# A change to a kernel

A Trainium2 kernel in raw Bass. Each change is traced through the code before it is run; then its result is given, and at the end why.

## The inputs

From the reference program:

~~~python
kernel_name = 'mk_gnn_preln_d2_gnn_r8_460af6'
~~~

The reference program's inputs, by name, type and shape:

~~~text
x: float32 [1250, 512]
src: int32 [21250]
dst: int32 [21250]
node_vec1: float32 [1250, 1]
L0_gnn_f_w1: float32 [64, 16]
L0_gnn_f_b1: float32 [16]
L0_gnn_f_w2: float32 [16, 16]
L0_gnn_f_b2: float32 [16]
L0_gnn_s1_w: float32 [4, 16, 512]
L0_gnn_s1_b: float32 [4, 512]
L0_gnn_b1_w: float32 [4, 16, 512]
L0_gnn_b1_b: float32 [4, 512]
L0_gnn_wq: float32 [4, 512, 512]
L0_gnn_bq: float32 [4, 512]
L0_gnn_wk: float32 [4, 512, 512]
L0_gnn_bk: float32 [4, 512]
L0_gnn_wv: float32 [4, 512, 512]
L0_gnn_bv: float32 [4, 512]
L0_gnn_wo: float32 [4, 512, 512]
L0_gnn_bo: float32 [4, 512]
L0_gnn_s2_w: float32 [4, 16, 512]
L0_gnn_s2_b: float32 [4, 512]
L0_gnn_b2_w: float32 [4, 16, 512]
L0_gnn_b2_b: float32 [4, 512]
L0_gnn_m_w1: float32 [4, 512, 512]
L0_gnn_m_b1: float32 [4, 512]
L0_gnn_m_w2: float32 [4, 512, 512]
L0_gnn_m_b2: float32 [4, 512]
L1_gnn_W1: float32 [512, 512]
L1_gnn_b1: float32 [512]
L1_gnn_W2: float32 [512, 512]
L1_gnn_b2: float32 [512]
~~~

## The kernel

This version passes the check below. Parts that the changes do not touch are left out, as marked.

~~~python
from contextlib import ExitStack
import concourse.bass as bass
from concourse import mybir
ALU = mybir.AluOpType
ACT = mybir.ActivationFunctionType
F32 = mybir.dt.float32
F32R = mybir.dt.float32r
F16 = mybir.dt.float16
BF16 = mybir.dt.bfloat16
I32 = mybir.dt.int32
AX_X = mybir.AxisListType.X
N = 1250
D = 512
E = 21250
L = 4
# ... lines 16 to 19 left out
T = 125
NT = N // T
W = 2 * T
NC = NT // 2
KD = D // 128
# ... lines 25 to 30 left out
SCALE = DH ** -0.5
# ... lines 32 to 35 left out
COLS = [(0, 512), (512, 1024), (1024, N)]
PIECES = [(0, 4), (4, 8), (8, NT)]
AHEAD = 2
AHEAD_OF = "sb y yT yTp zC v_e ct ct_t ct_e bst_out bdone ttr Te zB k_e Tp cnt_out q_st qg wa vt".split()
LOW_ROWS = 112
def build(nc, x, src, dst, node_vec1, f_w1, f_b1, f_w2, f_b2, s1_w, s1_b, b1_w, b1_b, wq, bq, wk, bk, wv, bv,
          wo, bo, s2_w, s2_b, b2_w, b2_b, m_w1, m_b1, m_w2, m_b2, g_W1, g_b1, g_W2, g_b2, out):
    counts_dram = nc.dram_tensor("counts_scratch", [N, N], F32, kind="Internal").ap()
    q_dram = nc.dram_tensor("q_scratch", [NC, 128, KD * W], F32, kind="Internal").ap()
    bias_dram = nc.dram_tensor("edge_bias_scratch", [N, N], F32, kind="Internal").ap()
    with ExitStack() as ctx:
        at = [(nc.sbuf_base + 31) // 32 * 32]
        def place(name, shape, dt, where):
            return nc.alloc_sbuf_tensor_at(name, shape, dt, offset=where)
# ... lines 50 to 59 left out
        def sem(name):
            return ctx.enter_context(nc.semaphore(name))
        z = sb("z", [T, NT, D])
        r_kv = region(2 * 4 * KD * N + 2 * 4 * NT * D)
# ... lines 64 to 67 left out
        xn = pbuf[:, 0:2 * D].rearrange("p (u d) -> p u d", u=2)
        y = pbuf[:, 2 * D:4 * D].rearrange("p (u d) -> p u d", u=2)
        r_pt = region(2 * 2 * 4 * NT * W + 2 * 4 * N)
        PT = place("PT", [T, 2, 2, NT, W], F32R, r_pt)
        wa = place("wa", [128, 3, 2, KD, D], F32R, r_pt)
        WV, WK, WQ = (wa[:, i] for i in range(3))
        r_bt = r_pt + 2 * 2 * 4 * NT * W
# ... lines 75 to 89 left out
        yT = place("yT", [128, 2, KD, W], F32R, r_qg)
# ... lines 91 to 93 left out
        ident = sb("ident", [128, 128])
        cols = sb("cols", [128, 3 * L * KD + KD])
# ... lines 96 to 99 left out
        mv = sb("mv", [T, 2, 2])
        lnv = sb("lnv", [T, 2])
        r0 = sb("r0", [T, 2])
        nt_a = sb("nt_a", [T, 2])
        nt_b = sb("nt_b", [T, 2])
        nt_c = sb("nt_c", [T, 2])
        rstd = sb("rstd", [T, 2])
        ztmp = sb("ztmp", [T, 2, D])
# ... lines 108 to 111 left out
        deg = sb("deg", [T, NT])
        dis = sb("dis", [T, NT])
        dis0 = sb("dis0", [T, NT])
        dis_a = sb("dis_a", [T, NT])
        dis_b = sb("dis_b", [T, NT])
        def packer(start, end):
            cur = [start]
            def pack(name, shape, dt=F32):
                here = cur[0]
                n = 1
                for k in shape[1:]:
                    n *= k
                cur[0] += (n * (2 if dt in (F16, BF16) else 4) + 31) // 32 * 32
                assert cur[0] <= end + 31, (name, cur[0] - start)
# ... lines 126 to 141 stand in the diff
        h1T = early("h1T", [C, N])
        oh_src = early("oh_src", [T, 2 * TRIO, N], BF16)
        oh_dst = early("oh_dst", [T, 2 * TRIO, T + 1], BF16)
        iota16 = early("iota16", [T, N], F16)
        iota_i = early("iota_i", [T, N], I32)
        zeros16 = early("zeros16", [T, D], BF16)
# ... lines 148 to 179 left out
        ps = ctx.enter_context(nc.psum_tensor("ps", [128, 8, 512], F32))
        psf = ps[:, :, :].rearrange("p b n -> p (b n)")
# ... lines 182 to 186 left out
        ps_q = ps[:, 6:8, :]
# ... lines 188 to 190 left out
        for name in ("x_ld edge_ld small_ld brow_ld ident consts edge_f edge_t edgeT brow_t cols emb_u emb_r emb_f emb emb_h "
                     "h1 cond_mm condT rm rel cand cand_t red red_t tab prefix tabi onehot0 onehot1 oh_used0 oh_used1 ct_mm ct ct_t ct_e "
                     "i_st bln bmask bdone bst_out cnt_out condS0 condS lnhi lnS onesr "
                     "bn stats lnv r0 nw xn sb ysc y yTp yT condc condc_used "
# ... lines 195 to 201 stand in the diff
            return ((0, LOW_ROWS), (LOW_ROWS, T))
        def settled(eng):
            eng.sem_inc(s["settled"], 1)
        @block.sync
        def _(sp):
            def move(to, of, name):
                for a, b in ((0, LOW_ROWS), (LOW_ROWS, T)):
                    sp.dma_start(to[a:b], of[a:b]).then_inc(s[name], 16)
# ... lines 210 to 213 left out
            sp.dma_start(nb[:, :], node_vec1.rearrange("n a -> a n").to_broadcast([2 * NFREQ, N])).then_inc(s["small_ld"], 16)
# ... lines 215 to 218 left out
            for i, b in enumerate((bq, bk, m_b1)):
                sp.dma_start(brow[i * L * KD:(i + 1) * L * KD, :], b.rearrange("l (k p) -> (l k) p", p=128)).then_inc(s["brow_ld"], 16)
            sp.dma_start(brow[3 * L * KD:3 * L * KD + KD, :], g_b1.rearrange("(k p) -> k p", p=128)).then_inc(s["brow_ld"], 16)
            for t in range(NT):
                move(z[:, t, :], x[t * T:(t + 1) * T, :], "x_ld")
            def load_w(slot, w, name):
                sp.dma_start(slot, w.rearrange("(k p) n -> p k n", p=128)).then_inc(s[name], 16)
# ... lines 226 to 240 left out
            def load_o(l):
                load_w(WO, lay(wo, l), "ldO")
                sp.dma_start(bob[:, :], row(bo, l).to_broadcast([T, D])).then_inc(s["ldO"], 16)
            def load_m(l):
                load_w(wm[:, 1], lay(m_w1, l), "ldM")
                load_w(wm[:, 2], lay(m_w2, l), "ldM")
                sp.dma_start(b2b[:, :], row(m_b2, l).to_broadcast([T, D])).then_inc(s["ldM"], 16)
# ... lines 248 to 258 left out
            by_tile = [d.rearrange("(a p) m -> p a m", p=T) for d in (counts_dram, bias_dram)]
            with sp.Fori(0, NT) as t:
                sp.wait_ge(s["ct_e"], AHEAD + 3 * (t + 1))
                move(by_tile[0][:, :, bass.ds(t * T, T)], cblk, "cnt_out")
                sp.wait_ge(s["bdone"], AHEAD + t + 1)
                move(by_tile[1][:, :, bass.ds(t * T, T)], blk_bias, "bst_out")
            sp.wait_ge(s["bst_out"], AHEAD + 32 * NT)
# ... lines 266 to 274 stand in the diff
                    sp.dma_start(q_view(c), qc_flat).then_inc(s["q_st"], 16)
                sp.wait_ge(s["q_mm"], KD * NC * (l + 1))
                settled(sp)
                for u in range(2):
                    load_bias(0, u)
                sp.wait_ge(s["q_st"], AHEAD + 16 * NC * (l + 1))
                settled(sp)
                sp.dma_start(qc_flat, q_view(0)).then_inc(s["q_ld"], 16)
                sp.wait_ge(s["lnS"], 2 * l + 1)
                settled(sp)
                load_ln(l, s2_w, s2_b, b2_w, b2_b)
                with sp.Fori(0, NC - 1) as g:
                    G = l * NC + g
                    sp.wait_ge(s["qg"], AHEAD + H * (G + 1))
                    sp.dma_start(qc_flat, q_view(g + 1)).then_inc(s["q_ld"], 16)
                    for u in range(2):
                        sp.wait_ge(s["ttr"], AHEAD + (UNITS * G + UNITS - 1 + u))
                        load_bias(g + 1, u)
                sp.wait_ge(s["lnS"], 2 * l + 2)
                settled(sp)
                if not last:
                    load_ln(l + 1, s1_w, s1_b, b1_w, b1_b)
                sp.wait_ge(s["PV"], H * NC * (l + 1))
                settled(sp)
                if not last:
                    load_attn(l + 1, wa_raw)
# ... lines 301 to 326 stand in the diff
            sp.wait_ge(s["g_out"], 32 * NT)
        @block.gpsimd
        def _(pool):
# ... lines 330 to 334 left out
            g.memset(ident[:, :], 0.0).then_inc(s["ident"], 1)
            pool.wait_ge(s["ident"], 1)
            g.affine_select(out=ident[:, :], in_=ident[:, :], compare_op=ALU.not_equal, fill=1.0, base=0,
                            pattern=[[-1, 128]], channel_multiplier=1).then_inc(s["ident"], 1)
            g.iota(iota_i[:, :], pattern=[[1, N]], base=0, channel_multiplier=0).then_inc(s["consts"], 1)
# ... lines 340 to 394 left out
            def cond_chunk(f, c):
                pool.wait_ge(s["sb"], AHEAD + f)
                settled(pool)
                g.tensor_copy(condc[:, :], condS[:, bass.ds(c * W, W)].bitcast(F32)).then_inc(s["condc"], 1)
# ... lines 399 to 401 left out
            def q_head(G, h):
# ... lines 403 to 407 left out
                g.tensor_tensor(qg[:, 1, h, :], qc[:, h, :], qg[:, 0, h, :].bitcast(F32), ALU.subtract).then_inc(s["qg"], 1)
            def v_split(l, c):
                for u in range(2):
# ... lines 411 to 415 left out
                    g.tensor_copy(vh, ztmp[:, u, :]).then_inc(s["vhi"], 1)
                    pool.wait_ge(s["vhi"], i + 1)
                    g.tensor_tensor(vl, ztmp[:, u, :], vh.bitcast(F32), ALU.subtract).then_inc(s["v_e"], 1)
            def attn_bias(l):
                pool.wait_ge(s["ldO"], 32 * (l + 1))
                pool.wait_ge(s["xn"], 2 * NC * l + NC)
                settled(pool)
                for i in range(NT):
                    g.tensor_tensor(z[:, i, :], z[:, i, :], bob[:, :], ALU.add).then_inc(s["zb"], 1)
            def mlp_bias(l, c):
                pool.wait_ge(s["ldM"], 48 * (l + 1))
                pool.wait_ge(s["xn"], 2 * NC * l + NC + c + 1)
# ... lines 428 to 433 stand in the diff
                    settled(pool)
                    g.tensor_tensor(hT[:, 1, j, :], qc[:, j, :], hT[:, 0, j, :].bitcast(F32), ALU.subtract).then_inc(s["h_e"], 1)
            def layer(l, last):
                with pool.Fori(0, NC - 1) as c:
                    cond_chunk(2 * NC * l + c + 1, c + 1)
                    v_split(l, c)
                pool.wait_ge(s["v_mm"], NC * (l + 1))
                settled(pool)
                q_head(l * NC, 0)
                v_split(l, NC - 1)
                for h in range(1, H):
                    q_head(l * NC, h)
                attn_bias(l)
                with pool.Fori(0, NC - 1) as g_:
                    G = l * NC + g_
                    for h in range(H):
                        pool.wait_ge(s["S"], UNITS * G + 2 * h + 2)
                        q_head(G + 1, h)
# ... lines 452 to 463 stand in the diff
                    split_ln(2 * l + 2)
                    cond_chunk(2 * NC * (l + 1), 0)
            pool.wait_ge(s["cnt_out"], AHEAD + 32 * NT)
            pool.wait_ge(s["bst_out"], AHEAD + 32 * NT)
# ... lines 468 to 474 stand in the diff
            sc = nc.scalar
            act.wait_ge(s["emb_f"], 1)
            sc.activation(embT[:, :], phr[:, :], ACT.Sin, scale=6.2831850).then_inc(s["emb"], 1)
# ... lines 478 to 480 left out
            sc.activation(h1T[:, :], psf[0:C, ACC[1]:ACC[1] + N], ACT.Silu, bias=fb[:, 0:1]).then_inc(s["h1"], 1)
            sc.preload_act_table_set("natural_log_exp_and_others")
            act.wait_ge(s["cond_mm"], 3)
            for a, b in COLS:
                sc.activation(condT[0:C, a:b], psf[0:C, ACC[1] + a:ACC[1] + b], ACT.Identity, bias=fb[:, 1:2]).then_inc(s["condT"], 1)
            def count_out(t):
# ... lines 487 to 489 left out
                sc.activation(ct[t % 2], psf[0:T, ACC[t % 2]:ACC[t % 2] + N], ACT.Copy, accum_out=deg[:, t:t + 1]).then_inc(s["ct"], 1)
            def blocks_out(t):
                act.wait_ge(s["cnt_out"], AHEAD + 32 * t)
                if t > 0:
                    act.wait_ge(s["bmask"], t)
                for p, (a, b) in enumerate(PIECES):
                    act.wait_ge(s["ct_t"], AHEAD + (t * 3 + p + 1))
                    sc.activation(cblk[:, a:b, :], ps_q[0:T, p % 2, 0:(b - a) * T].rearrange("p (t n) -> p t n", n=T),
                                  ACT.Copy).then_inc(s["ct_e"], 1)
                act.wait_ge(s["ct_e"], AHEAD + 3 * (t + 1))
                act.wait_ge(s["bdone"], AHEAD + t)
                sc.activation(blk_ln[:, :, :], cblk[:, :, :], ACT.Ln, bias=ln_at[:, :]).then_inc(s["bln"], 1)
                sc.activation(blk_mask[:, :, :], cblk[:, :, :], ACT.Relu, bias=big[:, :], scale=-BIG).then_inc(s["bmask"], 1)
            def split_wa_hi():
                act.wait_ge(s["ldA"], 64)
                for i in range(3):
                    sc.activation(wa[:, i, 0], wm[:, i], ACT.Copy).then_inc(s["wa_hi"], 1)
            def node_relu():
                act.wait_ge(s["i_st"], 2)
                sc.activation(dis_a[:, :], mv_all[:, :, 1], ACT.Ln, bias=eps[:, :]).then_inc(s["i_st"], 1)
                act.wait_ge(s["i_st"], 3)
                sc.activation(dis0[:, :], dis_a[:, :], ACT.Exp, scale=-0.5).then_inc(s["i_st"], 1)
                act.wait_ge(s["i_st"], 9)
                for t in range(NT):
                    sc.activation(z[:, t, :], z[:, t, :], ACT.Relu, bias=dis_b[:, t:t + 1], scale=dis[:, t:t + 1]).then_inc(s["z0"], 1)
# ... lines 515 to 521 left out
            def rsqrt0(f):
                act.wait_ge(s["stats"], f + 1)
# ... lines 524 to 530 stand in the diff
                                  ACT.Copy).then_inc(s["yThi"], 1)
            def q_out(l, c):
                act.wait_ge(s["q_st"], AHEAD + 16 * (l * NC + c))
                act.wait_ge(s["qg"], AHEAD + H * NC * l)
                for j in range(KD):
                    act.wait_ge(s["q_mm"], KD * (l * NC + c) + (j | 1) + 1)
                    sc.activation(qc[:, j, :], ps_q[:, j // 2, (j % 2) * W:(j % 2 + 1) * W], ACT.Identity,
                                  bias=cols[:, bass.ds(l * KD + j, 1)], scale=SCALE).then_inc(s["q_e"], 1)
            def k_out(l, c):
                for j in range(KD):
                    act.wait_ge(s["k_mm"], KD * (l * NC + c) + (j | 1) + 1)
                    sc.activation(kT[:, 0, j, bass.ds(c * W, W)], ps_yT[:, j // 2, (j % 2) * W:(j % 2 + 1) * W], ACT.Identity,
                                  bias=cols[:, bass.ds(l * KD + (L * KD + j), 1)]).then_inc(s["khi"], 1)
            def h_out(l, c):
                for j in range(KD):
                    act.wait_ge(s["h_mm"], KD * (l * NC + c) + (j | 1) + 1)
                    for o, name in ((hT[:, 0, j, :], "hhi"), (qc[:, j, :], "hraw")):
                        sc.activation(o, ps_q[:, j // 2, (j % 2) * W:(j % 2 + 1) * W], ACT.Relu,
                                      bias=cols[:, bass.ds(2 * L * KD + l * KD + j, 1)]).then_inc(s[name], 1)
            def split_m(l):
                act.wait_ge(s["ldM"], 48 * (l + 1))
                act.wait_ge(s["PV"], H * NC * (l + 1))
                for i in range(2):
                    sc.activation(wmS[:, i, 0], wm[:, 1 + i], ACT.Copy).then_inc(s["wm_hi"], 1)
# ... lines 555 to 559 left out
            def turn_out(U, h, u):
                for i, (a, b) in enumerate(PIECES):
                    act.wait_ge(s["Tp"], AHEAD + 3 * U + i + 1)
                    sc.activation(PT[:, h % 2, 0, a:b, u * T:(u + 1) * T],
                                  ps_T[0:T, i, 0:(b - a) * T].rearrange("p (t n) -> p t n", n=T), ACT.Copy).then_inc(s["Thi"], 1)
            def attn_out(G, h):
                act.wait_ge(s["PV"], H * G + h + 1)
                sc.activation(outTg[:, h, :], ps_q[:, h % 2, 0:W], ACT.Copy).then_inc(s["oT"], 1)
# ... lines 568 to 576 left out
            def attn_rest(G, last, norm=None):
                for k in range(2, UNITS):
                    unit(G, k, last)
                    if last and k == UNITS - 1:
# ... lines 581 to 587 stand in the diff
                    rsqrt0(f + c + 1)
                    q_out(l, c)
                    k_out(l, c)
# ... lines 591 to 596 stand in the diff
                with act.Fori(0, NC - 1) as g_:
                    attn_rest(l * NC + g_, False)
                    attn_first(l * NC + g_ + 1, True)
                f2 = 2 * NC * l + NC
# ... lines 601 to 626 stand in the diff
            dve.wait_ge(s["edge_ld"], 16 * 4)
            for i, r in ((0, 128), (1, EC - 128), (2, 128), (3, EC - 128)):
# ... lines 629 to 632 left out
            v.tensor_scalar(freq[:, :], freq_i[:, :], 1.0 / 16, None, ALU.mult).then_inc(s["prefix"], 1)
# ... lines 634 to 708 left out
                v.tensor_copy(cols[:, L * KD:], ps[:, 6, L * KD:3 * L * KD + KD]).then_inc(s["cols"], 1)
# ... lines 710 to 732 left out
                v.tensor_tensor(wa[:, i, 1], wm[:, i], wa[:, i, 0].bitcast(F32), ALU.subtract).then_inc(s["wa"], 1)
# ... lines 734 to 738 left out
            def cond_split():
# ... lines 740 to 744 left out
                v.tensor_tensor(condS[64:64 + C + 1, :], condT[:, :], condS[0:C + 1, :].bitcast(F32), ALU.subtract).then_inc(s["condS"], 1)
# ... lines 746 to 759 left out
            def front_stats(f, c):
                for u in range(2):
                    e = v.bn_stats(stats[:, u, :], tile_of(c, u))
                e.then_inc(s["bn"], 1)
                dve.wait_ge(s["bn"], f + 1)
                settled(dve)
                for u in range(2):
                    e = v.bn_aggr(mv[:, u, :], stats[:, u, :])
                e.then_inc(s["stats"], 1)
            def tile_of(c, u):
# ... lines 770 to 775 stand in the diff
                                       op1=ALU.mult).then_inc(s["nw"], 1)
                dve.wait_ge(s["nw"], 4 * f + 1)
                v.tensor_tensor(nt_b[:, :], nt_a[:, :], r0[:, :], ALU.mult).then_inc(s["nw"], 1)
                dve.wait_ge(s["nw"], 4 * f + 2)
                v.tensor_scalar(nt_c[:, :], nt_b[:, :], -0.5, 1.5, ALU.mult, ALU.add).then_inc(s["nw"], 1)
# ... lines 781 to 789 stand in the diff
                dve.wait_ge(s["yTp"], AHEAD + 2 * f)
                for u in range(2):
                    e = v.scalar_tensor_tensor(out=y[:, u, :], in0=ps_sb[:, u, 0, :], scalar=1.0, in1=xn[:, u, :],
                                               op0=ALU.add, op1=ALU.mult)
                e.then_inc(s["ysc"], 1)
                dve.wait_ge(s["ysc"], f + 1)
# ... lines 796 to 802 stand in the diff
                                    yT[:, 0, 2 * a:2 * a + 2].bitcast(F32).rearrange("p k n -> p (k n)"),
                                    ALU.subtract).then_inc(s["yT"], 1)
            def split_m(l, i):
                dve.wait_ge(s["wm_hi"], 2 * l + i + 1)
                v.tensor_tensor(wmS[:, i, 1], wm[:, 1 + i], wmS[:, i, 0].bitcast(F32), ALU.subtract).then_inc(s["wmS"], 1)
            def k_out(l, c):
                for j in range(KD):
                    dve.wait_ge(s["khi"], KD * (l * NC + c) + (j | 1) + 1)
                    v.scalar_tensor_tensor(out=kT[:, 1, j, bass.ds(c * W, W)], in0=ps_yT[:, j // 2, (j % 2) * W:(j % 2 + 1) * W],
                                           scalar=cols[:, bass.ds(l * KD + (L * KD + j), 1)],
                                           in1=kT[:, 0, j, bass.ds(c * W, W)].bitcast(F32), op0=ALU.add,
                                           op1=ALU.subtract).then_inc(s["k_e"], 1)
            def v_out(l, c):
# ... lines 816 to 818 left out
                for u in range(2):
                    v.tensor_tensor(ztmp[:, u, :], ps_q[0:T, u, :], bvb[:, :], ALU.add).then_inc(s["vt"], 1)
            def score_max(G, U, u, first):
# ... lines 822 to 826 left out
                v.tensor_tensor_reduce(out=P[:, u, :], in0=ps_S, in1=bt[:, u, :], scale=-1.0, scalar=FLOOR,
                                       op0=ALU.add, op1=ALU.min, accum_out=nmx[:, u:u + 1]).then_inc(s["ttr"], 1)
# ... lines 829 to 835 left out
            def turn_low(U, h, u):
                for i, (a, b) in enumerate(PIECES):
                    dve.wait_ge(s["Thi"], 3 * U + i + 1)
                    o = PT[:, h % 2, :, a:b, u * T:(u + 1) * T]
                    v.tensor_tensor(o[:, 1], ps_T[0:T, i, 0:(b - a) * T].rearrange("p (t n) -> p t n", n=T),
                                    o[:, 0].bitcast(F32), ALU.subtract).then_inc(s["Te"], 1)
            def attn_add(l, g_):
                G = l * NC + g_
                for u in range(2):
                    dve.wait_ge(s["zb"], 2 * G + u + 1)
                    dve.wait_ge(s["wo_mm"], 2 * G + u + 1)
                    v.tensor_tensor(tile_of(g_, u), ps_q[0:T, u, :], tile_of(g_, u), ALU.add).then_inc(s["zB"], 1)
            def mlp_add(l, c):
                a = l * NC + c
                for u in range(2):
                    dve.wait_ge(s["zm"], 2 * a + u + 1)
                    dve.wait_ge(s["o_mm"], 2 * a + u + 1)
                    v.tensor_tensor(tile_of(c, u), ps_q[0:T, u, :], tile_of(c, u), ALU.add).then_inc(s["zC"], 1)
# ... lines 854 to 867 left out
            def attn_rest(l, g_, last):
                for k in range(2, UNITS):
# ... lines 870 to 883 stand in the diff
                settled(dve)
                with dve.Fori(0, NC - 1) as c:
                    front_stats(f + c + 1, c + 1)
                    front_norm(f + c + 1, c + 1)
                    k_out(l, c)
                    front_mod(f + c + 1)
                    v_out(l, c)
# ... lines 891 to 896 stand in the diff
                    normalise(UNITS * NC * l + u, u)
                attn_first(l, 0, False)
                with dve.Fori(0, NC - 1) as g_:
# ... lines 900 to 902 left out
                f2 = 2 * NC * l + NC
# ... lines 904 to 913 left out
                settled(dve)
                with dve.Fori(0, NC - 1) as c:
                    front_stats(f2 + c + 1, c + 1)
                    front_norm(f2 + c + 1, c + 1)
                    front_mod(f2 + c + 1)
                    mlp_add(l, c)
# ... lines 920 to 925 stand in the diff
                    front_mod(f2 + NC)
                mlp_add(l, NC - 1)
            dve.wait_ge(s["z0"], NT)
            dve.wait_ge(s["ct_t"], AHEAD + 3 * NT)
            front_stats(0, 0)
            front_norm(0, 0)
            front_mod(0)
            yT_low(0)
# ... lines 934 to 975 stand in the diff
            for t in range(NT):
                dve.wait_ge(s["g_ft"], t + 1)
                v.scalar_tensor_tensor(out=ztmp[:, t % 2, :], in0=ps[0:T, t % 2, :], scalar=dis[:, t:t + 1], in1=bvb[:, :],
                                       op0=ALU.mult, op1=ALU.add).then_inc(s["g_fin"], 1)
                dve.wait_ge(s["g_fin"], t + 1)
                v.tensor_tensor(z[:, t, :], z[:, t, :], ztmp[:, t % 2, :], ALU.add).then_inc(s["g_fz"], 1)
        @block.tensor
        def _(pe):
            mm = nc.tensor.matmul
            turn = nc.tensor.transpose
            pe.wait_ge(s["ident"], 2)
# ... lines 987 to 994 left out
            turn(ps[:, 6, 0:nb_], brow[:, :], ident[0:nb_, 0:nb_]).then_inc(s["brow_t"], 1)
            pe.wait_ge(s["cand"], 1)
            turn(ps[0:2 * NT, 5, 0:128], cand[:, 0, :], ident[:, :])
            turn(ps[0:2 * NT, 5, 128:EC], cand[0:EC - 128, 1, :], ident[0:EC - 128, 0:EC - 128]).then_inc(s["cand_t"], 1)
            pe.wait_ge(s["red"], 1)
            turn(ps[0:1, 5, 256:256 + 2 * NT], red[:, 0:1], ident[0:2 * NT, 0:2 * NT]).then_inc(s["red_t"], 1)
# ... lines 1001 to 1033 left out
            for a, b in COLS:
                mm(psf[0:C, ACC[1] + a:ACC[1] + b], fw1[:, :], embT[:, a:b], start=True, stop=True).then_inc(s["emb_h"], 1)
            pe.wait_ge(s["h1"], 1)
            for a, b in COLS:
                mm(psf[0:C, ACC[1] + a:ACC[1] + b], fw2[:, :], h1T[:, a:b], start=True, stop=True).then_inc(s["cond_mm"], 1)
            pe.wait_ge(s["condT"], 3)
            pe.wait_ge(s["cols"], 1)
# ... lines 1041 to 1045 left out
            def product(out_, lhs, rhs, start, stop):
                for i, (a, b) in enumerate(((0, 0), (0, 1), (1, 0))):
                    e = mm(out_, lhs(a), rhs(b), start=start and i == 0, stop=stop and i == 2)
                return e
            def scale_bias(f, i):
                pe.wait_ge(s["condc"], f + 1)
                pe.wait_ge(s["lnS"], i + 1)
                pe.wait_ge(s["y"], AHEAD + f)
                for u in range(2):
# ... lines 1055 to 1061 stand in the diff
                    pe.wait_ge(s["k_e"], AHEAD + k_e)
                for k in range(KD):
                    for u in range(2):
                        o = (k % 2) * W + u * T
                        e = turn(ps_yT[:, k // 2, o:o + T], y[:, u, k * 128:(k + 1) * 128], ident[0:T, 0:T])
                    if k % 2:
                        e.then_inc(s["yTp"], 1)
            def features(out_banks, w, rhs, name, f=None, free=None):
                for j in range(KD):
                    if free is not None and j % 2 == 0:
                        pe.wait_ge(s[free[0]], AHEAD + free[1] - 1 + j // 2)
                    for k in range(KD):
                        if f is not None and j == 0 and k % 2 == 0:
                            pe.wait_ge(s["yT"], AHEAD + 2 * f + k // 2 + 1)
# ... lines 1076 to 1078 left out
            def nodes(u, lhs, w, blocks=None):
                for k in range(KD):
                    if blocks is not None:
                        pe.wait_ge(s["h_e"], blocks + k + 1)
                    e = product(ps_q[0:T, u, :], lambda i: lhs[:, i, k, u * T:(u + 1) * T], lambda i: w[:, i, k, :],
                                k == 0, k == KD - 1)
                return e
            def project(l, c, more):
                a, f = l * NC + c, 2 * NC * l + c
                pe.wait_ge(s["wa"], AHEAD + 3 * (l + 1))
# ... lines 1089 to 1158 left out
            def layer(l, last):
                pe.wait_ge(s["zC"], AHEAD + 2 * NC * l)
                settled(pe)
                with pe.Fori(0, NC - 1) as c:
                    project(l, c, True)
                project(l, NC - 1, False)
                pe.wait_ge(s["k_e"], AHEAD + KD * NC * (l + 1))
                for u in range(2):
                    scores(l * NC, UNITS * NC * l + u, 0, u)
                pe.wait_ge(s["v_e"], AHEAD + 2 * NC * (l + 1))
                settled(pe)
                attn_first(l * NC, False)
                pe.wait_ge(s["ldO"], 32 * (l + 1))
                settled(pe)
                with pe.Fori(0, NC - 1) as g_:
                    attn_rest(l * NC + g_, False)
                    attn_first(l * NC + g_ + 1, True)
                attn_rest(l * NC + NC - 1, True)
                pe.wait_ge(s["ttr"], AHEAD + UNITS * NC * (l + 1))
                pe.wait_ge(s["Te"], AHEAD + 3 * UNITS * NC * (l + 1))
                scale_bias(2 * NC * l + NC, 2 * l + 1)
                attend(l * NC + NC - 1, H - 1, 2)
                attn_project(l * NC + NC - 1)
                turn_y(2 * NC * l + NC)
                pe.wait_ge(s["zB"], AHEAD + 2 * NC * (l + 1))
                settled(pe)
                with pe.Fori(0, NC - 1) as c:
                    mlp(l, c, 2 * l + 1)
                mlp(l, NC - 1, None if last else 2 * l + 2)
            pe.wait_ge(s["ct_e"], AHEAD + 3 * NT)
            scale_bias(0, 0)
            turn_y(0)
            with pe.Fori(0, L - 1) as l:
                layer(l, False)
            layer(L - 1, True)
            fg = 2 * NC * L
# ... lines 1195 to 1228 stand in the diff
            pe.wait_ge(s["g_hs"], 2 * NT)
            for t in range(NT):
# ... lines 1231 to 1237 stand in the diff
    "f_w1 f_b1 f_w2 f_b2 s1_w s1_b b1_w b1_b wq bq wk bk wv bv wo bo s2_w s2_b b2_w b2_b m_w1 m_b1 m_w2 m_b2").split()] + [
    "L1_gnn_W1", "L1_gnn_b1", "L1_gnn_W2", "L1_gnn_b2"]
def kernel(**inputs):
# ... lines 1241 to 1254 left out
~~~

## The check

Each version is built for the chip and then run in the instruction-level simulator with its race detector on. The run must end, and the outputs must be finite and agree with the reference within bounds. A version can fail by a data race, a semaphore race, a deadlock, NaN or inf, wrong values, a read of memory that it has not written, or a refusal by the build. The simulator fills memory that was never written with NaN and refuses most reads of bytes that still belong to an earlier tile.

## Change 1, to the kernel above

~~~diff
--- before.py
+++ after.py
@@ -126,16 +126,21 @@
                 return place(name, shape, dt, here)
             return pack
         kv_end = r_kv + 2 * 4 * (KD * N + NT * D)
-        late = packer(r_kv, kv_end)
-        counts = late("counts", [T, NT, N])
+        late = packer(r_kv, r_kv + 4 * KD * D)
         disb = late("disb", [128, N])
-        aggT = late("aggT", [128, KD, N])
         ones = late("ones", [T, 128])
+        behind_w1 = packer(r_kv + 4 * KD * D, r_kv + 4 * 3 * KD * D)
+        behind_h = packer(r_kv + 4 * 8 * KD * D, kv_end)
+        in_wmS = packer(r_kv + 4 * 3 * KD * D, r_kv + 4 * 8 * KD * D)
+        counts = [place_in(f"counts{t}", [T, N]) for t, place_in in
+                  enumerate([behind_w1] * 3 + [behind_h] * 3 + [in_wmS] * 4)]
+        aggT = in_wmS("aggT", [128, KD, N])
+        yT2 = place("yT2", [128, 2, KD, W], F32R, r_kv + 4 * 7 * KD * D)
         hs = place("hs", [T, NT, D], F32, r_wm)
         W2 = place("W2", [128, KD, D], F32, r_pt + 2 * 4 * KD * D)
-        late2 = packer(r_bt, r_bt + 2 * 4 * N)
+        xs = place("xs", [T, 8, D], F32, r_pt + 3 * 4 * KD * D)
+        late2 = packer(r_pt + 5 * 4 * KD * D, r_bt + 2 * 4 * N)
         diags = late2("diags", [T, N])
-        xs = late2("xs", [T, 2, D])
         early = packer(r_kv, kv_end)
         early2 = packer(r_bt, r_bt + 2 * 4 * N)
         embT = early2("embT", [2 * NFREQ, N])
@@ -195,7 +200,7 @@
                      "ldA ldLN ldO ldM q_mm q_e k_mm k_e v_mm v_e "
                      "zb zm S ttr exp dmx rden P Tp Te PV oT wo_mm zB st0 st1 qg qgh q_st q_ld khi vt vhi Thi wa_hi wa wm_hi wmS yThi hhi hraw ldG "
                      "h_mm h_e o_mm zC "
-                     "g_cnt g_x g_xz g_A g_dg g_diag g_bc g_disb g_hs_mm g_hs g_ag g_agd g_agT g_ft g_fin g_fz g_out z0 settled").split():
+                     "g_cnt g_cnt2 g_x zx g_nb g_A g_dg g_diag g_bc g_disb g_hs_mm g_hs g_ag g_agd g_agT g_ft g_fin g_fz g_out z0 settled").split():
             s[name] = sem(name)
         block = ctx.enter_context(nc.Block())
         def rows(ap2):
@@ -266,9 +271,9 @@
             sp.wait_ge(s["wa"], AHEAD + 3)
             load_o(0)
             load_m(0)
-            def load_x(c):
-                for u in range(2):
-                    move(xs[:, u, :], x[(2 * c + u) * T:(2 * c + u + 1) * T, :], "g_x")
+            def load_x():
+                for i in range(NT):
+                    move(xs[:, i, :] if i < 8 else ztmp[:, i - 8, :], x[i * T:(i + 1) * T, :], "g_x")
             def layer(l, last):
                 with sp.Fori(0, NC) as c:
                     sp.wait_ge(s["q_e"], KD * (l * NC + c + 1))
@@ -301,26 +306,24 @@
                 else:
                     load_w(wa_raw[:, 0], g_W1, "ldA")
                     sp.dma_start(bvb[:, :], g_b2.rearrange("(a n) -> a n", a=1).to_broadcast([T, D])).then_inc(s["ldA"], 16)
-                    load_x(0)
+                    load_x()
+                    load_w(W2[:, :, :], g_W2, "ldG")
+                    sp.wait_ge(s["cnt_out"], AHEAD + 32 * NT)
+                    for t in range(6):
+                        move(counts[t], counts_dram[t * T:(t + 1) * T, :], "g_cnt")
                 sp.wait_ge(s["zB"], AHEAD + (2 * NC * (l + 1)))
                 settled(sp)
                 if not last:
                     load_o(l + 1)
-                sp.wait_ge(s["zC"], AHEAD + (2 * NC * (l + 1)))
                 if not last:
+                    sp.wait_ge(s["zC"], AHEAD + (2 * NC * (l + 1)))
                     load_m(l + 1)
-                else:
-                    sp.wait_ge(s["wa"], AHEAD + 3 * L + 1)
-                    load_w(W2[:, :, :], g_W2, "ldG")
             with sp.Fori(0, L - 1) as l:
                 layer(l, False)
             layer(L - 1, True)
-            for c in range(1, NC):
-                sp.wait_ge(s["g_xz"], c)
-                load_x(c)
-            sp.wait_ge(s["cnt_out"], AHEAD + 32 * NT)
-            for t in range(NT):
-                move(counts[:, t, :], counts_dram[t * T:(t + 1) * T, :], "g_cnt")
+            sp.wait_ge(s["o_mm"], 2 * NC * L)
+            for t in range(6, NT):
+                move(counts[t], counts_dram[t * T:(t + 1) * T, :], "g_cnt2")
             for t in range(NT):
                 sp.wait_ge(s["g_fz"], t + 1)
                 move(out[t * T:(t + 1) * T, :], z[:, t, :], "g_out")
@@ -428,6 +431,12 @@
                 settled(pool)
                 for i in (2 * c, 2 * c + 1):
                     g.tensor_tensor(z[:, i, :], z[:, i, :], b2b[:, :], ALU.add).then_inc(s["zm"], 1)
+            def add_x(c):
+                pool.wait_ge(s["g_x"], 32 * NT)
+                pool.wait_ge(s["zC"], AHEAD + 2 * NC * (L - 1) + 2 * (c + 1))
+                settled(pool)
+                for i in (2 * c, 2 * c + 1):
+                    g.tensor_tensor(z[:, i, :], z[:, i, :], xs[:, i, :] if i < 8 else ztmp[:, i - 8, :], ALU.add).then_inc(s["zx"], 1)
             def h_low(l, c):
                 for j in range(KD):
                     pool.wait_ge(s["hraw"], KD * (l * NC + c) + j + 1)
@@ -452,12 +461,15 @@
                 split_ln(2 * l + 1)
                 cond_chunk(2 * NC * l + NC, 0)
                 mlp_bias(l, 0)
+                cond_chunk(2 * NC * l + NC + 1, 1)
                 for c in range(NC):
-                    if c + 1 < NC:
-                        cond_chunk(2 * NC * l + NC + c + 1, c + 1)
+                    if c + 2 < NC:
+                        cond_chunk(2 * NC * l + NC + c + 2, c + 2)
                     h_low(l, c)
                     if c + 1 < NC:
                         mlp_bias(l, c + 1)
+                    if last and c > 0:
+                        add_x(c - 1)
                     if 0 < c < 4 and not (last and c > 1):
                         split_wa(wa_raw, l + 1, c - 1, 32 if last else 64, KD)
                 if not last:
@@ -468,7 +480,7 @@
             with pool.Fori(0, L - 1) as l:
                 layer(l, False)
             layer(L - 1, True)
-            pool.wait_ge(s["zC"], AHEAD + 2 * NC * L)
+            add_x(NC - 1)
             g.memset(ones[:, :], 1.0).then_inc(s["onesr"], 1)
         @block.scalar
         def _(act):
@@ -524,7 +536,14 @@
                 sc.activation(lnv[:, :], mv[:, :, 1], ACT.Ln, bias=eps[:, :]).then_inc(s["lnv"], 1)
                 act.wait_ge(s["lnv"], f + 1)
                 sc.activation(r0[:, :], lnv[:, :], ACT.Exp, scale=-0.5).then_inc(s["r0"], 1)
-            def yT_out(f):
+            def front_relu(c):
+                f = 2 * NC * L + c
+                act.wait_ge(s["g_nb"], c + 1)
+                act.wait_ge(s["yTp"], AHEAD + 2 * f - 2)
+                for u in range(2):
+                    e = sc.activation((xn if c % 2 else y)[:, u, :], z[:, 2 * c + u, :], ACT.Relu, bias=nt_a[:, u:u + 1], scale=rstd[:, u:u + 1])
+                e.then_inc(s["y"], 1)
+            def yT_out(f, yT=yT):
                 for a in range(2):
                     act.wait_ge(s["yTp"], AHEAD + 2 * f + a + 1)
                     sc.activation(yT[:, 0, 2 * a:2 * a + 2].rearrange("p k n -> p (k n)"), ps_yT[:, a, 0:2 * W],
@@ -581,7 +600,12 @@
                         rsqrt0(norm)
                     if k % 2:
                         attn_out(G, k // 2 - 1)
-            def layer(l):
+            def degrees():
+                act.wait_ge(s["g_dg"], 1)
+                sc.activation(dis_a[:, :], dis_b[:, :], ACT.Ln).then_inc(s["g_dg"], 1)
+                act.wait_ge(s["g_dg"], 2)
+                sc.activation(dis0[:, :], dis_a[:, :], ACT.Exp, scale=-0.5).then_inc(s["g_dg"], 1)
+            def layer(l, last):
                 f = 2 * NC * l
                 with act.Fori(0, NC - 1) as c:
                     yT_out(f + c)
@@ -591,6 +615,8 @@
                 yT_out(f + NC - 1)
                 q_out(l, NC - 1)
                 k_out(l, NC - 1)
+                if last:
+                    degrees()
                 exp_unit(UNITS * NC * l, 0)
                 exp_unit(UNITS * NC * l + 1, 1)
                 attn_first(l * NC, False)
@@ -601,26 +627,40 @@
                 attn_rest(l * NC + NC - 1, True, f2)
                 attn_out(l * NC + NC - 1, H - 1)
                 split_m(l)
-                with act.Fori(0, NC) as c:
-                    yT_out(f2 + c)
-                    rsqrt0(f2 + c + 1)
-                    h_out(l, c)
+                if last:
+                    for c in range(NC):
+                        yT_out(f2 + c)
+                        rsqrt0(f2 + c + 1)
+                        if c == NC - 1:
+                            front_relu(0)
+                        h_out(l, c)
+                    rsqrt0(f2 + NC + 1)
+                    front_relu(1)
+                else:
+                    with act.Fori(0, NC) as c:
+                        yT_out(f2 + c)
+                        rsqrt0(f2 + c + 1)
+                        h_out(l, c)
             rsqrt0(0)
-            with act.Fori(0, L) as l:
-                layer(l)
+            with act.Fori(0, L - 1) as l:
+                layer(l, False)
+            layer(L - 1, True)
             fg = 2 * NC * L
             yT_out(fg)
-            act.wait_ge(s["g_dg"], 1)
-            sc.activation(dis_a[:, :], dis_b[:, :], ACT.Ln).then_inc(s["g_dg"], 1)
-            act.wait_ge(s["g_dg"], 2)
-            sc.activation(dis0[:, :], dis_a[:, :], ACT.Exp, scale=-0.5).then_inc(s["g_dg"], 1)
-            for c in range(1, NC):
-                rsqrt0(fg + c)
-                yT_out(fg + c)
+            for c in range(NC):
+                if c + 1 < NC:
+                    yT_out(fg + c + 1, yT2 if c % 2 == 0 else yT)
+                if c + 2 < NC:
+                    rsqrt0(fg + c + 2)
+                    front_relu(c + 2)
+                for u in range(2):
+                    act.wait_ge(s["g_hs_mm"], 2 * c + u + 1)
+                    sc.activation(hs[:, 2 * c + u, :], ps_q[0:T, u, :], ACT.Copy, scale=dis[:, 2 * c + u:2 * c + u + 1]).then_inc(s["g_hs"], 1)
             for j in range(KD):
-                act.wait_ge(s["g_agd"], j + 1)
-                sc.activation(aggT[:, j, :], aggT[:, j, :], ACT.Relu,
-                              bias=cols[:, 3 * L * KD + j:3 * L * KD + j + 1]).then_inc(s["g_agT"], 1)
+                for p, (a, b) in enumerate(COLS):
+                    act.wait_ge(s["g_agd"], 3 * j + p + 1)
+                    sc.activation(aggT[:, j, a:b], aggT[:, j, a:b], ACT.Relu,
+                                  bias=cols[:, 3 * L * KD + j:3 * L * KD + j + 1]).then_inc(s["g_agT"], 1)
         @block.vector
         def _(dve):
             v = nc.vector
@@ -770,6 +810,11 @@
                 i = 2 * c + u
                 return z[:, i, :] if isinstance(i, int) else z[:, bass.ds(i, 1), :].rearrange("p a d -> p (a d)")
             def front_norm(f, c):
+                front_rstd(f)
+                for u in range(2):
+                    e = v.tensor_scalar(xn[:, u, :], tile_of(c, u), mv[:, u, 0:1], rstd[:, u:u + 1], ALU.subtract, ALU.mult)
+                e.then_inc(s["xn"], 1)
+            def front_rstd(f):
                 dve.wait_ge(s["r0"], f + 1)
                 dve.wait_ge(s["stats"], f + 1)
                 v.scalar_tensor_tensor(out=nt_a[:, :], in0=mv[:, :, 1], scalar=EPS, in1=r0[:, :], op0=ALU.add,
@@ -781,9 +826,6 @@
                 dve.wait_ge(s["nw"], 4 * f + 3)
                 v.tensor_tensor(rstd[:, :], nt_c[:, :], r0[:, :], ALU.mult).then_inc(s["nw"], 1)
                 dve.wait_ge(s["nw"], 4 * f + 4)
-                for u in range(2):
-                    e = v.tensor_scalar(xn[:, u, :], tile_of(c, u), mv[:, u, 0:1], rstd[:, u:u + 1], ALU.subtract, ALU.mult)
-                e.then_inc(s["xn"], 1)
             def front_mod(f):
                 dve.wait_ge(s["sb"], AHEAD + f + 1)
                 dve.wait_ge(s["xn"], f + 1)
@@ -796,7 +838,7 @@
                 for u in range(2):
                     e = v.tensor_tensor(y[:, u, :], y[:, u, :], ps_sb[:, u, 1, :], ALU.add)
                 e.then_inc(s["y"], 1)
-            def yT_low(f):
+            def yT_low(f, yT=yT):
                 for a in range(2):
                     dve.wait_ge(s["yThi"], 2 * f + a + 1)
                     v.tensor_tensor(yT[:, 1, 2 * a:2 * a + 2].rearrange("p k n -> p (k n)"), ps_yT[:, a, 0:2 * W],
@@ -870,14 +912,22 @@
                     unit(l * NC + g_, k, last)
             def front_relu(c):
                 f = 2 * NC * L + c
-                dve.wait_ge(s["g_x"], 64 * (c + 1))
-                v.tensor_tensor(z[:, 2 * c:2 * c + 2, :], z[:, 2 * c:2 * c + 2, :], xs[:, :, :], ALU.add).then_inc(s["g_xz"], 1)
-                dve.wait_ge(s["g_xz"], c + 1)
+                dve.wait_ge(s["zx"], 2 * (c + 1))
                 front_stats(f, c)
-                front_norm(f, c)
-                dve.wait_ge(s["xn"], f + 1)
-                dve.wait_ge(s["yTp"], AHEAD + 2 * f)
-                v.tensor_scalar(y, xn, 0.0, None, ALU.max).then_inc(s["y"], 1)
+                front_rstd(f)
+                v.scalar_tensor_tensor(out=nt_a[:, :], in0=mv[:, :, 0], scalar=-1.0, in1=rstd[:, :], op0=ALU.mult,
+                                       op1=ALU.mult).then_inc(s["g_nb"], 1)
+            def degrees():
+                v.tensor_scalar(dis_b[:, :], deg[:, :], 1.0, None, ALU.add).then_inc(s["g_dg"], 1)
+                dve.wait_ge(s["g_dg"], 3)
+                v.tensor_tensor(dis_a[:, :], dis_b[:, :], dis0[:, :], ALU.mult).then_inc(s["g_dg"], 1)
+                dve.wait_ge(s["g_dg"], 4)
+                v.tensor_tensor(dis_a[:, :], dis_a[:, :], dis0[:, :], ALU.mult).then_inc(s["g_dg"], 1)
+                dve.wait_ge(s["g_dg"], 5)
+                v.tensor_scalar(dis_b[:, :], dis_a[:, :], -0.5, 1.5, ALU.mult, ALU.add).then_inc(s["g_dg"], 1)
+                dve.wait_ge(s["g_dg"], 6)
+                v.tensor_tensor(dis[:, :], dis_b[:, :], dis0[:, :], ALU.mult).then_inc(s["g_dg"], 1)
+                dve.wait_ge(s["g_dg"], 7)
             def layer(l, last):
                 f = 2 * NC * l
                 dve.wait_ge(s["zC"], AHEAD + f)
@@ -891,6 +941,8 @@
                     yT_low(f + c + 1)
                 k_out(l, NC - 1)
                 v_out(l, NC - 1)
+                if last:
+                    degrees()
                 for u in range(2):
                     score_max(l * NC, UNITS * NC * l + u, u, True)
                 for u in range(2):
@@ -920,6 +972,7 @@
                 dve.wait_ge(s["zC"], AHEAD + f + 2 * (NC - 1))
                 if last:
                     front_relu(0)
+                    front_relu(1)
                 else:
                     front_stats(f2 + NC, 0)
                     front_norm(f2 + NC, 0)
@@ -934,42 +987,30 @@
             with dve.Fori(0, L - 1) as l:
                 layer(l, False)
             layer(L - 1, True)
-            v.tensor_scalar(dis_b[:, :], deg[:, :], 1.0, None, ALU.add).then_inc(s["g_dg"], 1)
-            dve.wait_ge(s["g_dg"], 3)
-            v.tensor_tensor(dis_a[:, :], dis_b[:, :], dis0[:, :], ALU.mult).then_inc(s["g_dg"], 1)
-            dve.wait_ge(s["g_dg"], 4)
-            v.tensor_tensor(dis_a[:, :], dis_a[:, :], dis0[:, :], ALU.mult).then_inc(s["g_dg"], 1)
-            dve.wait_ge(s["g_dg"], 5)
-            v.tensor_scalar(dis_b[:, :], dis_a[:, :], -0.5, 1.5, ALU.mult, ALU.add).then_inc(s["g_dg"], 1)
-            dve.wait_ge(s["g_dg"], 6)
-            v.tensor_tensor(dis[:, :], dis_b[:, :], dis0[:, :], ALU.mult).then_inc(s["g_dg"], 1)
-            dve.wait_ge(s["g_dg"], 7)
             fg = 2 * NC * L
             dve.wait_ge(s["zC"], AHEAD + fg)
-            for c in range(NC):
+            for c in range(1, NC):
                 if c + 1 < NC:
                     front_relu(c + 1)
-                for u in range(2):
-                    dve.wait_ge(s["g_hs_mm"], 2 * c + u + 1)
-                    v.tensor_scalar(hs[:, 2 * c + u, :], ps_q[0:T, u, :], dis[:, 2 * c + u:2 * c + u + 1], None,
-                                    ALU.mult).then_inc(s["g_hs"], 1)
-                if c + 1 < NC:
-                    yT_low(fg + c + 1)
+                yT_low(fg + c, yT2 if c % 2 else yT)
+                if c == 1:
+                    for t in range(NT):
+                        e = v.tensor_scalar(diags[:, t * T:(t + 1) * T], ident[0:T, 0:T], dis[:, t:t + 1], None, ALU.mult)
+                    e.then_inc(s["g_diag"], 1)
+            dve.wait_ge(s["g_cnt"], 32 * 6)
+            dve.wait_ge(s["g_cnt2"], 32 * 4)
+            for t in range(NT):
+                e = v.tensor_tensor(counts[t][:, t * T:(t + 1) * T], counts[t][:, t * T:(t + 1) * T], ident[0:T, 0:T], ALU.add)
+            e.then_inc(s["g_A"], 1)
             dve.wait_ge(s["wa"], AHEAD + 3 * L + 1)
-            for t in range(NT):
-                e = v.tensor_scalar(diags[:, t * T:(t + 1) * T], ident[0:T, 0:T], dis[:, t:t + 1], None, ALU.mult)
-            e.then_inc(s["g_diag"], 1)
-            dve.wait_ge(s["g_cnt"], 32 * NT)
-            for t in range(NT):
-                e = v.tensor_tensor(counts[:, t, t * T:(t + 1) * T], counts[:, t, t * T:(t + 1) * T], ident[0:T, 0:T], ALU.add)
-            e.then_inc(s["g_A"], 1)
             dve.wait_ge(s["g_bc"], 1)
-            v.tensor_copy(disb[:, :], psf[:, 0:N]).then_inc(s["g_disb"], 1)
+            v.tensor_copy(disb[:, :], psf[:, 1536:1536 + N]).then_inc(s["g_disb"], 1)
             dve.wait_ge(s["g_disb"], 1)
             for j in range(KD):
-                dve.wait_ge(s["g_ag"], j + 1)
                 o = 1536 * (j % 2)
-                v.tensor_tensor(aggT[:, j, :], psf[:, o:o + N], disb[:, :], ALU.mult).then_inc(s["g_agd"], 1)
+                for p, (a, b) in enumerate(COLS):
+                    dve.wait_ge(s["g_ag"], 3 * j + p + 1)
+                    v.tensor_tensor(aggT[:, j, a:b], psf[:, o + a:o + b], disb[:, a:b], ALU.mult).then_inc(s["g_agd"], 1)
             for t in range(NT):
                 dve.wait_ge(s["g_hs_mm"], NT + t + 1)
                 v.tensor_scalar(hs[:, t, :], ps_q[0:T, t % 2, :], dis[:, t:t + 1], None, ALU.mult).then_inc(s["g_hs"], 1)
@@ -1055,7 +1096,7 @@
                     for a in range(2):
                         e = mm(ps_sb[:, u, a, :], condc[:, u * T:(u + 1) * T], lnS[:, a, :], start=True, stop=True)
                 e.then_inc(s["sb"], 1)
-            def turn_y(f, k_e=None):
+            def turn_y(f, k_e=None, y=y):
                 pe.wait_ge(s["y"], AHEAD + f + 1)
                 pe.wait_ge(s["yT"], AHEAD + 2 * f)
                 if k_e is not None:
@@ -1195,34 +1236,40 @@
             pe.wait_ge(s["wa"], AHEAD + 3 * L + 1)
             pe.wait_ge(s["zC"], AHEAD + 2 * NC * L)
             for c in range(NC):
+                if c + 1 < NC:
+                    turn_y(fg + c + 1, None, y if c % 2 else xn)
                 pe.wait_ge(s["yT"], AHEAD + 2 * (fg + c + 1))
-                pe.wait_ge(s["g_hs"], 2 * c)
-                for u in range(2):
-                    nodes(u, yT, WV).then_inc(s["g_hs_mm"], 1)
-                if c + 1 < NC:
-                    turn_y(fg + c + 1)
+                for u in range(2):
+                    if c > 0:
+                        pe.wait_ge(s["g_hs"], 2 * c - 1 + u)
+                    nodes(u, yT2 if c % 2 else yT, WV).then_inc(s["g_hs_mm"], 1)
             pe.wait_ge(s["g_diag"], 1)
             pe.wait_ge(s["onesr"], 1)
             for a, b in COLS:
-                e = mm(psf[:, a:b], ones[:, :], diags[:, a:b], start=True, stop=True)
+                e = mm(psf[:, 1536 + a:1536 + b], ones[:, :], diags[:, a:b], start=True, stop=True)
             e.then_inc(s["g_bc"], 1)
-            pe.wait_ge(s["g_disb"], 1)
             pe.wait_ge(s["g_A"], 1)
             pe.wait_ge(s["g_hs"], NT)
             for j in range(KD):
-                if j >= 2:
-                    pe.wait_ge(s["g_agd"], j - 1)
+                if j == 1:
+                    pe.wait_ge(s["g_disb"], 1)
                 o = 1536 * (j % 2)
-                for a, b in COLS:
+                for p, (a, b) in enumerate(COLS):
+                    if j >= 2:
+                        pe.wait_ge(s["g_agd"], 3 * (j - 2) + p + 1)
                     for m in range(NT):
-                        e = mm(psf[:, o + a:o + b], hs[:, m, j * 128:(j + 1) * 128], counts[:, m, a:b],
+                        e = mm(psf[:, o + a:o + b], hs[:, m, j * 128:(j + 1) * 128], counts[m][:, a:b],
                                start=(m == 0), stop=(m == NT - 1))
-                e.then_inc(s["g_ag"], 1)
-            pe.wait_ge(s["g_agT"], KD)
+                    e.then_inc(s["g_ag"], 1)
+            pe.wait_ge(s["g_agT"], 3 * (KD - 1) + 1)
             pe.wait_ge(s["ldG"], 16)
             for t in range(NT):
                 if t >= 2:
                     pe.wait_ge(s["g_hs"], NT + t - 1)
+                if t == 4:
+                    pe.wait_ge(s["g_agT"], 3 * (KD - 1) + 2)
+                if t == 8:
+                    pe.wait_ge(s["g_agT"], 3 * KD)
                 for k in range(KD):
                     e = mm(ps_q[0:T, t % 2, :], aggT[:, k, t * T:(t + 1) * T], W2[:, k, :], start=(k == 0), stop=(k == KD - 1))
                 e.then_inc(s["g_hs_mm"], 1)
@@ -1231,7 +1278,7 @@
                 if t >= 2:
                     pe.wait_ge(s["g_fin"], t - 1)
                 for m in range(NT):
-                    e = mm(ps[0:T, t % 2, :], counts[:, m, t * T:(t + 1) * T], hs[:, m, :], start=(m == 0), stop=(m == NT - 1))
+                    e = mm(ps[0:T, t % 2, :], counts[m][:, t * T:(t + 1) * T], hs[:, m, :], start=(m == 0), stop=(m == NT - 1))
                 e.then_inc(s["g_ft"], 1)
 _P = "L0_gnn_"
 _INS = ["x", "src", "dst", "node_vec1"] + [_P + n for n in (
~~~

### Trace

1. Hunks in order.
- Layout: `counts` becomes ten tiles in `behind_w1`, `behind_h` and `in_wmS`. `aggT`, `disb` and `ones` move, `yT2` is new, and `xs` becomes [T,8,D] at r_pt+24576, with `diags` behind it.
- Semaphores: `g_xz` goes; `g_cnt2`, `zx` and `g_nb` come.
- SP: all x tiles, W2 and six count tiles load after the last `PV`. Four more load after `o_mm`.
- Pool: `add_x` is new, `cond_chunk` runs two chunks ahead in the MLP, and `ones` follows `add_x(NC-1)`.
- ACT: gains `front_relu`, `degrees` and the evacuation of `hs`. The last layer is peeled.
- DVE: `front_rstd` is split off, `front_relu` ends in `g_nb`, and the `g_agd` increments are per piece.
- PE: turns one chunk ahead, broadcast in banks 3-5, per-piece `g_ag`.

2. Space, with KD*D*4 = 8192 bytes.
- The kv region is 40000+40960 = 80960 bytes.
- `behind_w1`: 8192..24576, 3x5024 = 15072. It fits.
- `behind_h`: 65536..80960 is 15424, need 15072. It fits with 352 spare.
- `in_wmS`: 40960, need 20096+20000 = 40096. It fits.
- `late`: 5024+512 in 8192. `diags`: r_pt+40960..45960, below r_bt+10000 = r_pt+50000.
The packers' asserts hold.

3. Do the early loads overwrite live bytes? They follow `sp.wait_ge(s["PV"], H * NC * (l + 1))`. `xs` (24576..40960 of r_pt) lies over PT and the first 960 bytes of `r_bt`; W2 lies over slot 1 of `wa`. PT's last reader is PE for PV, and PE had waited `Te`. The bias reads (`ttr`) precede exp, and so PV. In the last layer `split_wa` runs only for c=1, slot 0 (r_pt..16384), so it meets neither W2 nor `xs`. `ztmp` was last used by `v_split`, whose `v_e` PE waits for before attending. kT and V are read out by PV. Places of `wa_raw`, `wmS` and `hT` are left out; the offsets 3, 7 and 8 x KD*D fit a three-slot `wa_raw`, then `wmS`, then `hT`.

4. DMA counts: each `move` gives 32. `g_x` is 10x32 = 320 = 32*NT. `g_cnt` is 192, `g_cnt2` is 128, and both are waited for in full. The Trainium skill's DMA page says only the full count means landed, and every such wait here is for the full count. Tiles 6..9 lie over `wmS`; `o_mm` at 2*NC*L is the last PE read of it.

5. `add_x`. Pool c=1 runs `add_x(0)`, needing `zC` for chunk 0, which is DVE's `mlp_add(0)`; before that DVE needs `sb` for f2+1, whose `condc` chunk was issued before the loop. Middle, c=5: `add_x(4)` needs `mlp_add(4)`, whose `h_e` came one trip earlier. End: `add_x(8)` at c=9, then `add_x(9)`. Each z tile is written by DVE (`zC`), then Pool (`zx`), then read by DVE after `zx`≥2(c+1) and by ACT after `g_nb`. No cycle through this chain.

6. Is y overwritten too early by ACT? `front_relu(0)` waits `yTp` ≥ AHEAD+2*fg-2, which covers only turns to fg-2, while y is read by turn fg-1. But ACT ran `yT_out(f2 + 9)` just before, which waited for AHEAD+2*fg. For c=1 the target is xn, last read by DVE before its own `g_nb`. For c=2 the wait is AHEAD+2*(fg+1), so turn fg is done. At c=9, xn needs turn fg+7, and the wait covers fg+8. Order holds, and PE's choice `y if c % 2 else xn` for turn c+1 matches.

7. `nt_a` and `rstd` are shared between DVE and ACT. DVE's next `front_rstd` waits for `r0` of f+1, which ACT produces after the previous `front_relu` activations on its FIFO queue. `mv` is rewritten only after `r0` of the earlier f. The value is Relu(rstd*z - mean*rstd), the same as before. The `y` increments pass from DVE to ACT only after turn fg-1, so no wait is open to both.

8. Deadlock at the seam. ACT c=9: `rsqrt0(fg)` needs DVE `front_stats(fg,0)`, after `mlp_add(8)` and `zx`≥2; both are met. `front_relu(0)` precedes `h_out(9)`, so a turn of fg before `nodes` can run. DVE's `front_relu(1)` needs `r0` fg+2, made by ACT after `h_out(9)`, which needs only `h_mm` of chunk 9. Then `mlp_add(9)`. The low half of yT for fg was already made in a left-out place, since the DVE tail before the change also began at fg+1.

9. Tail pipeline. PE c=0: turn fg+1 (xn), nodes(0). ACT c=0: `yT_out(fg+1, yT2)`, `rsqrt0(fg+2)`, relu 2, then hs 0,1. DVE c=1: relu 2, low of fg+1. PE c=1: turn fg+2 needs `y` of relu 2 and `yT` of fg+1, both present. Rewriting yT for fg+2 follows ACT's wait on `g_hs_mm` 2, so nodes(0) has read it. Bank 6+u: `g_hs` ≥ 2c-1+u is the prior evacuation of that bank. At c=9 ACT only evacuates. `yT2` over `hT`: PE turns fg+1 only after all `zC`. `aggT` over `yT2` is written after `g_ag`, hence after nodes(9).

10. PSUM. The broadcast goes to banks 3-5; nodes(9) waited for the last `yT`, so ps_yT readers are done. j=0 writes banks 0-2 while DVE copies 3-5; j=1 waits `g_disb`. For j=2, piece p waits `g_agd` p+1, one bank per piece. aggT columns: t=0..3 end at 500<512 (wait 10), t=4..7 end at 1000<1024 (wait 11), t=8 waits 12. Separate.

11. `ones` and `disb` lie over raw W1. DVE waits `wa` AHEAD+3L+1 before `disb`; Pool's memset follows its own split, many waits later. `degrees` moves earlier: DVE waits for 3 while ACT, after `k_out`, supplies 2 and 3; ACT needs nothing later from DVE there. `dis` reaches ACT through `g_nb`.

12. `cond_chunk` two ahead, in every layer. At trip c Pool waits `sb` ≥ AHEAD+f2+c+2, that is `scale_bias(f2+c+1)`, before `h_low(c)`. If PE issued that after the `nodes` of chunk c, which wait for `h_e`, the engines would lock. PE's `mlp` is left out. The previous order, chunk c+1 before `h_low(c)`, suits a `scale_bias` placed before `nodes`, but no printed line settles it. The `condc` count stays consecutive: f2, f2+1, then f2+2..f2+9.

13. Weighing: every printed chain closes. The riskiest new access is ACT writing y for fg, closed by `yT_out(f2 + c)` before it. The open doubt is step 12, a possible deadlock in unseen code. The forecast is a pass.

Verdict before the run: it passes the check (chance of passing: 75 in 100).

### Result

The version passed the check. It also gave the right result on a Trainium2 chip.

## Why change 1 passed

A near version deadlocked:

~~~text
DeadlockException: Deadlock detected!
simulate(): machine quiescent with 9 timeline(s) still parked — deadlock:
  Core 0: ACT waits for DVE, DVE waits for ACT.
  The program has branches, so an instruction said to be still to come may never run.
  Core 0: ACT is stuck at I-2838 (Activation, kernel.py:536): stats (Sem148) is 41 and must be >= 42. DVE I-5855 (BNStatsAggregate, kernel.py:807) would add 1, but comes 9 instructions after I-5842, where DVE is stuck; 2 more instructions would add to it.
[cut]
~~~

From that version to this one:

~~~diff
--- before.py
+++ after.py
@@ -973,4 +973,5 @@
                 if last:
                     front_relu(0)
+                    front_relu(1)
                 else:
                     front_stats(f2 + NC, 0)
~~~

The place most easily broken is the seam between layer and tail. With NT = 10, `NC = NT // 2` is 5, so fg = 40. After `h_out(l, c)`, ACT runs `rsqrt0(f2 + NC + 1)`, which waits for `stats` ≥ 42, and only after the layer does it run `yT_out(fg)`.

The line that keeps this right is DVE's `front_relu(1)`, placed before `mlp_add(l, NC - 1)`. Its `front_stats` makes `stats` 42. ACT answers with `r0` 42, `front_rstd` finishes, `g_nb` becomes 2, and ACT goes on to `yT_out(fg)`. `front_relu(1)` also needs `zx` ≥ 4, from `add_x(1)` in Pool's trip c = 2.

The near version lacks exactly that line. Its message has ACT waiting for `stats` ≥ 42 at 41, while the next adder, I-5855, lies behind I-5842, where DVE is stuck. I-5855 plus "2 more" makes three, which fits chunks 2, 3 and 4 of the tail loop.

The part of the message shown does not name DVE's wait. Likely it is `yThi` in the low half of yT for fg, issued in left-out lines near `mlp_add`; ACT supplies it only after the blocked wait. The rule, that in-order streams must not each await the other's later increment, comes from code and message.

The trace in hindsight. Step 8 decided it: `stats`, `r0`, then `front_relu(1)` ahead of the last `mlp_add`. It did not say what removing that order would lock, and its place for the low half of yT rested on left-out lines.

False numbers, since NC is 5. Step 5, "`add_x(8)` at c=9, then `add_x(9)`": at c=4 it is `add_x(3)`, then `add_x(4)`. Its "Middle, c=5" names a trip that does not exist; the middle trip, c=2, runs `add_x(1)`, which needs `mlp_add(1)`. Step 6, "`yT_out(f2 + 9)`": f2+4; and "At c=9, xn needs turn fg+7": the last chunk, 4, writes y, needs turn fg+2, and its wait covers that. Step 8, "ACT c=9", "`h_out(9)`" and "`mlp_add(9)`": chunk 4; "`mlp_add(8)`": `mlp_add(3)`. Steps 9 and 10, "nodes(9)": chunk 4; step 9, "At c=9 ACT only evacuates": c=4. Step 12, "f2+2..f2+9": f2+2..f2+4.

The pass settles step 12's doubt for the simulator; the chip result was right too. Steps 3, 4 and 9 guessed places of `wmS` and `hT`.

To carry over. When a software pipeline is peeled so that one engine asks for a later chunk's statistics before it emits the current chunk's output, check that the other engine produces those statistics before it waits for that output, and work out the trip count from the constants first.
